# First version of a hand-synchronised GRU scan over 64 steps with a residual add, using split float32r matmuls and per-engine loops

A Trainium2 kernel in raw Bass, reviewed for correctness before it was run.

## The reference

~~~python
import numpy as np
import jax
import jax.numpy as jnp
def _softmax(x, axis=-1):
    return jax.nn.softmax(x, axis=axis)
def _gelu(x):
    return jax.nn.gelu(x, approximate=True)
def _silu(x):
    return jax.nn.silu(x)
def _sigmoid(x):
    return jax.nn.sigmoid(x)
def _layernorm(x, axis=-1, eps=1e-05):
    m = jnp.mean(x, axis=axis, keepdims=True)
    v = jnp.var(x, axis=axis, keepdims=True)
    return (x - m) / jnp.sqrt(v + eps)
def _scatter_add(tgt, idx, src, axis=0):
    return tgt.at[idx].add(src)
def _segment_sum(src, seg, n):
    return jax.ops.segment_sum(src, seg, n)
kernel_name = 'mk_cond_resid_d1_seqx_r4_83507a'
def setup_inputs(seed: int=0):
    np.random.seed(seed)
    _w = jnp.asarray
    def _rec_inputs():
        import jax
        import jax.numpy as jnp
        _rk = jax.random.key(seed)
        x = -1.394e-06 + 0.9999 * jax.random.normal(jax.random.fold_in(_rk, 1), (128, 64, 512), jnp.float32)
        _lenS = 64 - jax.random.randint(jax.random.fold_in(_rk, 7), (128,), 0, max(1, 64 // 4) + 1, jnp.int32)
        _lenS2 = 64 - jax.random.randint(jax.random.fold_in(_rk, 8), (128,), 0, max(1, 64 // 4) + 1, jnp.int32)
        cond_2048 = -0.00499425 + 1.0058 * jax.random.normal(jax.random.fold_in(_rk, 11), (128, 512), jnp.float32)
        return (x, cond_2048)
    x, cond_2048 = _rec_inputs()
    def _L0_cond_setup():
        import jax, jax.numpy as jnp
        import numpy as np
        B, T, D = (16, 128, 512)
        key = jax.random.key(seed)
        k0, k1, k2, k3 = jax.random.split(key, 4)
        scale = 1.0 / np.sqrt(D)
        return {'initial_state': jax.random.normal(k0, (B, D), jnp.float32), 'inputs': jax.random.normal(k1, (B, T, D), jnp.float32), 'W_ih': jax.random.normal(k2, (D, 3 * D), jnp.float32) * scale, 'W_hh': jax.random.normal(k3, (D, 3 * D), jnp.float32) * scale, 'b_ih': jnp.zeros((3 * D,), jnp.float32), 'b_hh': jnp.zeros((3 * D,), jnp.float32)}
    _L0_cond_all = _L0_cond_setup()
    _L0_cond_in = {k: v for k, v in _L0_cond_all.items() if k in ('W_ih', 'W_hh', 'b_ih', 'b_hh')}
    del _L0_cond_all
    return {'x': x, 'cond_2048': cond_2048, 'L0_cond_W_ih': _L0_cond_in['W_ih'], 'L0_cond_W_hh': _L0_cond_in['W_hh'], 'L0_cond_b_ih': _L0_cond_in['b_ih'], 'L0_cond_b_hh': _L0_cond_in['b_hh']}
def reference(x, cond_2048, L0_cond_W_ih, L0_cond_W_hh, L0_cond_b_ih, L0_cond_b_hh):
    import jax
    import jax.numpy as jnp
    def _L0_cond_ref(initial_state, inputs, W_ih, W_hh, b_ih, b_hh):
        import jax, jax.numpy as jnp
        import numpy as np
        B, T, D = (16, 128, 512)
        def cell(h, x):
            gi = x @ W_ih + b_ih
            gh = h @ W_hh + b_hh
            i_r, i_z, i_n = jnp.split(gi, 3, axis=-1)
            h_r, h_z, h_n = jnp.split(gh, 3, axis=-1)
            r = jax.nn.sigmoid(i_r + h_r)
            z = jax.nn.sigmoid(i_z + h_z)
            n = jnp.tanh(i_n + r * h_n)
            h_new = (1.0 - z) * n + z * h
            return (h_new, h_new)
        xs = jnp.swapaxes(inputs, 0, 1)
        _, hs = jax.lax.scan(cell, initial_state, xs)
        return jnp.swapaxes(hs, 0, 1)
    x = x + _L0_cond_ref(cond_2048, x, L0_cond_W_ih, L0_cond_W_hh, L0_cond_b_ih, L0_cond_b_hh)
    return x
_drawn_inputs = setup_inputs
def setup_inputs(seed=0):
    import zlib
    import numpy as np
    out = dict(_drawn_inputs(seed))
    spreads = {'L0_cond_b_ih': (0.0, 0.1), 'L0_cond_b_hh': (0.0, 0.1)}
    factors = {}
    for name, (base, spread) in spreads.items():
        noise = np.random.default_rng([zlib.crc32(name.encode()), seed]).standard_normal(out[name].shape)
        drawn = base * np.exp(spread * noise) if base else spread * noise
        out[name] = jnp.asarray(drawn.astype(out[name].dtype))
    for name, factor in factors.items():
        out[name] = (out[name] * factor).astype(out[name].dtype)
    return out
~~~

## The kernel

A first version; none has passed the check yet.

The kernel keeps both GRU weight matrices resident in SBUF and splits weights, inputs and state into a rounded float32r part and its remainder. Three fast matmuls per chunk then give nearly fp32 precision. The input products for step t+1 are issued while the vector and scalar engines finish step t, and r and z accumulate input and state products in the same PSUM bank. The state is transposed on the tensor engine once per step. That transpose feeds both the next step's matmuls and the residual output, which is stored in transposed layout. Each engine but Pool runs a first block of four steps, a hardware loop over 14 blocks and a last block, ordered by monotone semaphores.

~~~python
from contextlib import ExitStack
import concourse.bass as bass
from concourse import mybir
P = 128
UNROLL = 4
GATE_R, GATE_Z, GATE_N = range(3)
LOAD_ORDER = (GATE_R, GATE_Z, GATE_N)
STATE_ORDER = (GATE_R, GATE_N, GATE_Z)
def build(nc, x_t, cond, w_ih, w_hh, b_ih, b_hh, out_t):
    f32 = mybir.dt.float32
    f32r = mybir.dt.float32r
    ALU = mybir.AluOpType
    ACT = mybir.ActivationFunctionType
    T = x_t.shape[0]
    D = cond.shape[1]
    C = D // P
    G = w_ih.shape[1] // D
    HALF = D // 2
    HC = C // 2
    TURNS = T // UNROLL
    LAST_BLOCK = T - UNROLL
    assert T % UNROLL == 0 and TURNS >= 3 and cond.shape[0] == P
    with ExitStack() as ctx:
        def sb(name, shape, dt=f32):
            return ctx.enter_context(nc.sbuf_tensor(name, shape, dt))
        def bank(name):
            return ctx.enter_context(nc.psum_tensor(name, [P, D], f32))
        def sem(name):
            return ctx.enter_context(nc.semaphore(name))
        wi_raw = sb("wi_raw", [P, G, C, D])
        wi_hi = sb("wi_hi", [P, G, C, D], f32r)
        wi_lo = sb("wi_lo", [P, G, C, D], f32r)
        wh_raw = sb("wh_raw", [P, G, C, D])
        wh_hi = sb("wh_hi", [P, G, C, D], f32r)
        wh_lo = sb("wh_lo", [P, G, C, D], f32r)
        bi = sb("bi", [P, G * D])
        bh = sb("bh", [P, G * D])
        identity = sb("identity", [P, P])
        x_raw = [sb(f"x_raw{s}", [P, D]) for s in range(UNROLL)]
        x_hi = [sb(f"x_hi{s}", [P, D], f32r) for s in range(2)]
        x_lo = [sb(f"x_lo{s}", [P, D], f32r) for s in range(2)]
        h = [sb(f"h{s}", [P, D]) for s in range(2)]
        hT_hi = sb("hT_hi", [P, D], f32r)
        hT_lo = sb("hT_lo", [P, D], f32r)
        gin = sb("gin", [P, D])
        ghn = sb("ghn", [P, D])
        pre_r = sb("pre_r", [P, D])
        pre_z = sb("pre_z", [P, D])
        r_gate = sb("r_gate", [P, D])
        z_gate = sb("z_gate", [P, D])
        r_ghn = sb("r_ghn", [P, D])
        pre_n = sb("pre_n", [P, D])
        n_gate = sb("n_gate", [P, D])
        h_less_n = sb("h_less_n", [P, D])
        z_part = sb("z_part", [P, D])
        out_sb = [sb(f"out_sb{s}", [P, D]) for s in range(2)]
        ps_r = [bank(f"ps_r{s}") for s in range(2)]
        ps_z = [bank(f"ps_z{s}") for s in range(2)]
        ps_in = bank("ps_in")
        ps_hn = bank("ps_hn")
        ps_hT = ctx.enter_context(nc.psum_tensor("ps_hT", [P, 2, D], f32))
        wi_loaded = [[sem(f"wi_loaded{g}{k}") for k in range(2)] for g in range(G)]
        wh_loaded = [[sem(f"wh_loaded{g}{k}") for k in range(2)] for g in range(G)]
        bias_loaded = sem("bias_loaded")
        cond_loaded = sem("cond_loaded")
        x_loaded = [sem(f"x_loaded{s}") for s in range(UNROLL)]
        out_stored = [sem(f"out_stored{s}") for s in range(2)]
        identity_zeroed = sem("identity_zeroed")
        identity_ready = sem("identity_ready")
        bias_ready = sem("bias_ready")
        w_hi_ready = sem("w_hi_ready")
        w_lo_ready = sem("w_lo_ready")
        x_hi_ready = sem("x_hi_ready")
        x_lo_ready = sem("x_lo_ready")
        in_sum_ready = sem("in_sum_ready")
        r_sum_ready = sem("r_sum_ready")
        hn_sum_ready = sem("hn_sum_ready")
        z_sum_ready = sem("z_sum_ready")
        gin_ready = sem("gin_ready")
        pre_r_ready = sem("pre_r_ready")
        r_ready = sem("r_ready")
        ghn_ready = sem("ghn_ready")
        r_ghn_ready = sem("r_ghn_ready")
        pre_n_ready = sem("pre_n_ready")
        n_ready = sem("n_ready")
        pre_z_ready = sem("pre_z_ready")
        z_ready = sem("z_ready")
        h_less_n_ready = sem("h_less_n_ready")
        z_part_ready = sem("z_part_ready")
        h_ready = sem("h_ready")
        hT_ready = [sem(f"hT_ready{k}") for k in range(2)]
        hT_hi_ready = [sem(f"hT_hi_ready{k}") for k in range(2)]
        hT_lo_ready = [sem(f"hT_lo_ready{k}") for k in range(2)]
        out_ready = sem("out_ready")
        halves = [slice(0, HALF), slice(HALF, D)]
        pieces = [(wi_raw, wi_hi, wi_lo, wi_loaded, w_ih, g, k) for g in LOAD_ORDER for k in range(2)]
        pieces += [(wh_raw, wh_hi, wh_lo, wh_loaded, w_hh, g, k) for g in STATE_ORDER for k in range(2)]
        w_pieces = {(w is w_hh, g, k): n + 1 for n, (_, _, _, _, w, g, k) in enumerate(pieces)}
        block = ctx.enter_context(nc.Block())
        @block.sync
        def _(sp):
            def load_x(t, u):
                sp.dma_start(x_raw[u][:, :], x_t[bass.ds(t, 1), :, :].rearrange("a p n -> p (a n)")
                             ).then_inc(x_loaded[u], 16)
            def load_piece(raw, hi, lo, loaded, w, g, k):
                rows = w[k * HC * P:(k + 1) * HC * P, g * D:(g + 1) * D]
                sp.dma_start(raw[:, g, k * HC:(k + 1) * HC, :],
                             rows.rearrange("(c p) n -> p c n", p=P)).then_inc(loaded[g][k], 16)
            load_x(0, 0)
            for piece in pieces[:G * 2]:
                load_piece(*piece)
            load_x(1, 1)
            for piece in pieces[G * 2:]:
                load_piece(*piece)
            for u in range(2, UNROLL):
                load_x(u, u)
            def step(t, u, more):
                sp.wait_ge(out_ready, t + 1)
                sp.dma_start(out_t[bass.ds(t, 1), :, :].rearrange("a p n -> p (a n)"), out_sb[u % 2][:, :]
                             ).then_inc(out_stored[u % 2], 16)
                if more:
                    load_x(t + UNROLL, u)
            for u in range(UNROLL):
                step(u, u, True)
            with sp.Fori(1, TURNS - 1) as turn:
                for u in range(UNROLL):
                    step(turn * UNROLL + u, u, True)
            for u in range(UNROLL):
                step(LAST_BLOCK + u, u, False)
            for s in range(2):
                sp.wait_ge(out_stored[s], 16 * (T // 2))
        @block.tensor
        def _(pe):
            def products(out, a_hi, a_lo, w_hi, w_lo, g, c, first, last):
                rows = slice(c * P, (c + 1) * P)
                nc.tensor.matmul(out[:, :], a_hi[:, rows], w_hi[:, g, c, :], start=first, stop=False)
                nc.tensor.matmul(out[:, :], a_hi[:, rows], w_lo[:, g, c, :], start=False, stop=False)
                return nc.tensor.matmul(out[:, :], a_lo[:, rows], w_hi[:, g, c, :], start=False, stop=last)
            def input_products(g, out, s, first_step):
                for c in range(C):
                    if first_step and c % HC == 0:
                        pe.wait_ge(w_lo_ready, w_pieces[False, g, c // HC])
                    last = products(out, x_hi[s], x_lo[s], wi_hi, wi_lo, g, c, c == 0, g == GATE_N and c == C - 1)
                return last
            def state_products(g, out, first_step):
                for c in range(C):
                    if first_step and c % HC == 0:
                        pe.wait_ge(w_lo_ready, w_pieces[True, g, c // HC])
                    last = products(out, hT_hi, hT_lo, wh_hi, wh_lo, g, c, g == GATE_N and c == 0, c == C - 1)
                return last
            def transpose_state(s):
                for k in range(2):
                    for c in range(HC):
                        rows = slice((k * HC + c) * P, (k * HC + c + 1) * P)
                        last = nc.tensor.transpose(ps_hT[:, k, c * P:(c + 1) * P], h[s][:, rows], identity[:, :])
                    last.then_inc(hT_ready[k], 1)
            pe.wait_ge(x_hi_ready, 1)
            pe.wait_ge(x_lo_ready, 1)
            input_products(GATE_R, ps_r[0], 0, True)
            input_products(GATE_Z, ps_z[0], 0, True)
            pe.wait_ge(identity_ready, 1)
            pe.wait_ge(cond_loaded, 16)
            transpose_state(1)
            last = input_products(GATE_N, ps_in, 0, True)
            last.then_inc(in_sum_ready, 1)
            def step(t, u, first_step=False, more=True):
                s, nxt = u % 2, (u + 1) % 2
                for n, g in enumerate(STATE_ORDER):
                    if n == 0:
                        pe.wait_ge(hT_lo_ready[0], t + 1)
                        pe.wait_ge(hT_lo_ready[1], t + 1)
                    if g == GATE_N and not first_step:
                        pe.wait_ge(ghn_ready, t)
                    out, ready = {GATE_R: (ps_r[s], r_sum_ready), GATE_Z: (ps_z[s], z_sum_ready),
                                  GATE_N: (ps_hn, hn_sum_ready)}[g]
                    state_products(g, out, first_step).then_inc(ready, 1)
                if more:
                    pe.wait_ge(x_hi_ready, t + 2)
                    pe.wait_ge(x_lo_ready, t + 2)
                    if not first_step:
                        pe.wait_ge(pre_r_ready, t)
                        pe.wait_ge(pre_z_ready, t)
                    input_products(GATE_R, ps_r[nxt], nxt, False)
                    input_products(GATE_Z, ps_z[nxt], nxt, False)
                pe.wait_ge(h_ready, t + 1)
                if not first_step:
                    pe.wait_ge(out_ready, t)
                transpose_state(s)
                if more:
                    pe.wait_ge(gin_ready, t + 1)
                    input_products(GATE_N, ps_in, nxt, False).then_inc(in_sum_ready, 1)
            for u in range(UNROLL):
                step(u, u, first_step=u == 0)
            with pe.Fori(1, TURNS - 1) as turn:
                for u in range(UNROLL):
                    step(turn * UNROLL + u, u)
            for u in range(UNROLL):
                step(LAST_BLOCK + u, u, more=u < UNROLL - 1)
        @block.scalar
        def _(act):
            act.dma_start(h[1][:, :], cond[:, :]).then_inc(cond_loaded, 16)
            act.dma_start(bi[:, :], b_ih.rearrange("(a n) -> a n", a=1).to_broadcast([P, G * D])).then_inc(bias_loaded, 16)
            act.dma_start(bh[:, :], b_hh.rearrange("(a n) -> a n", a=1).to_broadcast([P, G * D])).then_inc(bias_loaded, 16)
            def round_x(block_start, v):
                act.wait_ge(x_loaded[v], block_start * (16 // UNROLL) + 16)
                nc.scalar.activation(x_hi[v % 2][:, :], x_raw[v][:, :], ACT.Copy).then_inc(x_hi_ready, 1)
            def round_state(count):
                for k in range(2):
                    act.wait_ge(hT_ready[k], count)
                    nc.scalar.activation(hT_hi[:, halves[k]], ps_hT[:, k, 0:HALF], ACT.Copy
                                         ).then_inc(hT_hi_ready[k], 1)
            def round_piece(raw, hi, lo, loaded, w, g, k):
                act.wait_ge(loaded[g][k], 16)
                chunks = slice(k * HC, (k + 1) * HC)
                nc.scalar.activation(hi[:, g, chunks, :], raw[:, g, chunks, :], ACT.Copy).then_inc(w_hi_ready, 1)
            round_x(0, 0)
            for piece in pieces[:G * 2]:
                round_piece(*piece)
            round_x(0, 1)
            round_state(1)
            for piece in pieces[G * 2:]:
                round_piece(*piece)
            def step(base, u, more_x=True, more=True):
                t = base + u
                if more_x:
                    act.wait_ge(in_sum_ready, t + 1)
                    ahead = (u + 2) // UNROLL * UNROLL
                    round_x(base + ahead, u + 2 - ahead)
                act.wait_ge(pre_r_ready, t + 1)
                nc.scalar.activation(r_gate[:, :], pre_r[:, :], ACT.Sigmoid).then_inc(r_ready, 1)
                act.wait_ge(pre_n_ready, t + 1)
                nc.scalar.activation(n_gate[:, :], pre_n[:, :], ACT.Tanh).then_inc(n_ready, 1)
                act.wait_ge(pre_z_ready, t + 1)
                nc.scalar.activation(z_gate[:, :], pre_z[:, :], ACT.Sigmoid).then_inc(z_ready, 1)
                if more:
                    round_state(t + 2)
            for u in range(UNROLL):
                step(0, u)
            with act.Fori(1, TURNS - 1) as turn:
                for u in range(UNROLL):
                    step(turn * UNROLL, u)
            for u in range(UNROLL):
                step(LAST_BLOCK, u, more_x=u + 2 < UNROLL, more=u + 1 < UNROLL)
        @block.gpsimd
        def _(pool):
            nc.gpsimd.memset(identity[:, :], 0.0).then_inc(identity_zeroed, 1)
            pool.wait_ge(identity_zeroed, 1)
            nc.gpsimd.affine_select(out=identity[:, :], in_=identity[:, :], compare_op=ALU.not_equal, fill=1.0,
                                    base=0, pattern=[[-1, P]], channel_multiplier=1).then_inc(identity_ready, 1)
            def split_x(t, v):
                pool.wait_ge(x_hi_ready, t + 1)
                nc.gpsimd.tensor_tensor(x_lo[v % 2][:, :], x_raw[v][:, :], x_hi[v % 2][:, :].bitcast(f32),
                                        ALU.subtract).then_inc(x_lo_ready, 1)
            for v in range(UNROLL):
                split_x(v, v)
            with pool.Fori(1, TURNS) as turn:
                for v in range(UNROLL):
                    split_x(turn * UNROLL + v, v)
        @block.vector
        def _(dve):
            def split_piece(n, raw, hi, lo, loaded, w, g, k):
                dve.wait_ge(w_hi_ready, n + 1)
                chunks = slice(k * HC, (k + 1) * HC)
                nc.vector.tensor_tensor(lo[:, g, chunks, :], raw[:, g, chunks, :], hi[:, g, chunks, :].bitcast(f32),
                                        ALU.subtract).then_inc(w_lo_ready, 1)
            def split_state(count):
                for k in range(2):
                    dve.wait_ge(hT_hi_ready[k], count)
                    nc.vector.tensor_tensor(hT_lo[:, halves[k]], ps_hT[:, k, 0:HALF],
                                            hT_hi[:, halves[k]].bitcast(f32), ALU.subtract
                                            ).then_inc(hT_lo_ready[k], 1)
            for n in range(G * 2):
                split_piece(n, *pieces[n])
            split_state(1)
            for n in range(G * 2, 2 * G * 2):
                split_piece(n, *pieces[n])
            dve.wait_ge(bias_loaded, 32)
            nc.vector.tensor_tensor(bi[:, 0:2 * D], bi[:, 0:2 * D], bh[:, 0:2 * D], ALU.add).then_inc(bias_ready, 1)
            dve.wait_ge(bias_ready, 1)
            def columns(g):
                return slice(g * D, (g + 1) * D)
            def step(base, u, first_ring=False, more=True):
                t = base + u
                s, prev = u % 2, (u + 1) % 2
                add, mult, sub = ALU.add, ALU.mult, ALU.subtract
                tt = nc.vector.tensor_tensor
                dve.wait_ge(in_sum_ready, t + 1)
                tt(gin[:, :], ps_in[:, :], bi[:, columns(GATE_N)], add).then_inc(gin_ready, 1)
                dve.wait_ge(r_sum_ready, t + 1)
                tt(pre_r[:, :], ps_r[s][:, :], bi[:, columns(GATE_R)], add).then_inc(pre_r_ready, 1)
                dve.wait_ge(hn_sum_ready, t + 1)
                tt(ghn[:, :], ps_hn[:, :], bh[:, columns(GATE_N)], add).then_inc(ghn_ready, 1)
                dve.wait_ge(ghn_ready, t + 1)
                dve.wait_ge(r_ready, t + 1)
                tt(r_ghn[:, :], r_gate[:, :], ghn[:, :], mult).then_inc(r_ghn_ready, 1)
                dve.wait_ge(r_ghn_ready, t + 1)
                tt(pre_n[:, :], r_ghn[:, :], gin[:, :], add).then_inc(pre_n_ready, 1)
                dve.wait_ge(z_sum_ready, t + 1)
                tt(pre_z[:, :], ps_z[s][:, :], bi[:, columns(GATE_Z)], add).then_inc(pre_z_ready, 1)
                dve.wait_ge(n_ready, t + 1)
                tt(h_less_n[:, :], h[prev][:, :], n_gate[:, :], sub).then_inc(h_less_n_ready, 1)
                dve.wait_ge(h_less_n_ready, t + 1)
                dve.wait_ge(z_ready, t + 1)
                tt(z_part[:, :], z_gate[:, :], h_less_n[:, :], mult).then_inc(z_part_ready, 1)
                dve.wait_ge(z_part_ready, t + 1)
                tt(h[s][:, :], n_gate[:, :], z_part[:, :], add).then_inc(h_ready, 1)
                if more:
                    split_state(t + 2)
                else:
                    for k in range(2):
                        dve.wait_ge(hT_ready[k], t + 2)
                if not (first_ring and u < 2):
                    dve.wait_ge(out_stored[s], base * 8 + u // 2 * 16)
                tt(out_sb[s][:, :].rearrange("p (k n) -> p k n", k=2), ps_hT[:, :, 0:HALF],
                   x_raw[u][:, :].rearrange("p (k n) -> p k n", k=2), add).then_inc(out_ready, 1)
            for u in range(UNROLL):
                step(0, u, first_ring=True)
            with dve.Fori(1, TURNS - 1) as turn:
                for u in range(UNROLL):
                    step(turn * UNROLL, u)
            for u in range(UNROLL):
                step(LAST_BLOCK, u, more=u + 1 < UNROLL)
def kernel(**inputs):
    import numpy as np
    import concourse.bacc as bacc
    from concourse.bass_utils import run_bass_kernel_spmd
    x = np.ascontiguousarray(inputs["x"])
    B, T, D = x.shape
    C = D // P
    arrays = {
        "x_t": np.ascontiguousarray(x.transpose(1, 2, 0).reshape(T, C, P, B).transpose(0, 2, 1, 3)).reshape(T, P, C * B),
        "cond": np.ascontiguousarray(inputs["cond_2048"]),
        "w_ih": np.ascontiguousarray(inputs["L0_cond_W_ih"]),
        "w_hh": np.ascontiguousarray(inputs["L0_cond_W_hh"]),
        "b_ih": np.ascontiguousarray(inputs["L0_cond_b_ih"]),
        "b_hh": np.ascontiguousarray(inputs["L0_cond_b_hh"]),
    }
    nc = bacc.Bacc("TRN2", target_bir_lowering=False, num_devices=1)
    ins = [nc.dram_tensor(name, a.shape, mybir.dt.float32, kind="ExternalInput").ap() for name, a in arrays.items()]
    out = nc.dram_tensor("out_t", (T, P, C * B), mybir.dt.float32, kind="ExternalOutput").ap()
    build(nc, *ins, out)
    got = run_bass_kernel_spmd(nc, [arrays], core_ids=[0]).results[0]["out_t"]
    got = got.reshape(T, P, C, B).transpose(3, 0, 2, 1).reshape(B, T, D)
    return np.ascontiguousarray(got)
~~~

## The check

The check is the build for the chip, then a run in the instruction-level simulator with its race detector on. The run must end, and the outputs must be finite and agree with the reference within bounds. The ways it can end:

A. it passes
B. a data race: two accesses to the same memory (SBUF, PSUM or DRAM) that nothing orders, a PSUM bank conflict among them
C. a semaphore race: a wait that different increments can meet, or an increment or clear that is not ordered with a wait and can change what the wait sees
D. deadlock or hang: instructions wait on each other for ever, whether the build finds the cycle, the simulator stops, or the run times out
E. NaN or inf turns up in an output or on the way
F. wrong values: finite, but they differ from the reference by more than the check allows
G. a read of memory that was never written or still holds another tile's data, or an access out of bounds
H. the build refuses the kernel: no space, an operand or instruction that the hardware rules do not allow, or a check of the builder such as low-precision accumulation
I. the chip stops the program with an error

## The review, before the run

**Space.**
- SBUF per partition: six weight arrays of 24 KiB (144), biases 12, identity 0.5, `x_raw` 8, `x_hi`/`x_lo` 8, `h` 4, `hT_hi`/`hT_lo` 4, eleven temporaries 22, `out_sb` 4. The total is 206.5 KiB. The Trainium skill's "SBUF — State Buffer" gives about 208 KiB usable, so it fits with about 1.5 KiB spare.
- PSUM: 2 + 2 + 1 + 1 banks, plus two for `ps_hT`. Exactly eight.

**`ps_hT`, the most shared buffer.**
- Half k sits alone in bank k, so ACT can read bank 0 while PE transposes into bank 1.
- DVE reads bank k only after `hT_hi_ready[k]`, so after ACT's read. The output add reads both banks after both splits.
- PE rewrites it after `pe.wait_ge(out_ready, t)`. Step 0 skips that wait, but `hT_lo_ready[0]` and `hT_lo_ready[1]` ≥ 1 already cover both earlier readers.
- In the last step ACT does not read it, and DVE waits `hT_ready` ≥ 65. That is one prologue transpose plus 64.

**Other PSUM banks.**
- `ps_r[nxt]` and `ps_z[nxt]` were last read by DVE in step t-1. PE waits `pre_r_ready` and `pre_z_ready` ≥ t.
- `ps_in` is guarded by `gin_ready` ≥ t+1 and `ps_hn` by `ghn_ready` ≥ t.
- r and z start only at the first input product and stop only at the last state product. No other group opens in those banks meanwhile.

**`x_raw`, `x_hi`, `x_lo`.**
- ACT rounds x(t+2) after `in_sum_ready` ≥ t+1. The N products come last of the three gates, so all PE reads of that slot are done. Pool's reads precede `x_lo_ready`, which PE waited on.
- SP reloads `x_raw[u]` after `out_ready` ≥ t+1. That add follows ACT, Pool and PE through `in_sum_ready`.
- `x_loaded` target: block_start·4 + 16 = 16(turn+1). Correct.
- Rounds: 2 + 62 = 64. Pool splits 4 + 15·4 = 64. The last load in the loop is 59+4 = 63, in bounds.

**State and gates.**
- `hT_hi` and `hT_lo` are rewritten only after the new transpose, which PE issues behind the state products that read them.
- `h[s]` is rewritten two steps later. DVE has by then passed `hT_hi_ready`, which follows PE's transpose.
- `cond` reaches DVE through `cond_loaded`, PE, ACT and `hT_hi_ready`.
- `pre_r`, `pre_n` and `pre_z` are safe because DVE waits `r_ready`, `n_ready` and `z_ready` in the same step.
- DVE read-after-write pairs have waits. `gin` to `pre_n` has no direct wait, but `r_ghn_ready` comes from a later DVE instruction.

**Output.** The `out_stored[s]` target `base * 8 + u // 2 * 16` equals 16·(t//2), every earlier store from that slot. The final wait is 512 = 32 stores. No two transfers on one such semaphore overlap.

**Weights.** `w_pieces` numbers 1–6 in load order and 7–12 in state order. ACT and DVE both do six pieces, the first state, then six more. PE transposes after pieces 1–4, so no cycle forms.

**Steady-state deadlock.** PE step t needs only step t-1 products until `h_ready`. ACT's order r, n, z matches DVE's `pre_r`, `pre_n`, `pre_z`. ACT's x(t+2) load needs only the output of step t-2.

**Layout and numerics.**
- `x_t[t][p, c·B+b]` is a valid transposed stationary operand and matches `ps_hT` for the residual. The host inverse permutation is right.
- Gate order is r, z, n. b_hn stays inside r·h_n. n + z(h − n) equals the reference update.
- hi·hi + hi·lo + lo·hi drops only lo·lo.
- Each vector instruction has at most one PSUM input. Pool touches only SBUF.

**Least trust.** The SBUF margin, along with builder acceptance of the dynamic `bass.ds(t, 1)` slices and register-valued waits. No ordering fault was found.

A 0.77, B 0.06, C 0.03, D 0.03, E 0.01, F 0.03, G 0.01, H 0.05, I 0.01

Forecast: A.

## The result

The version passed the check.

## Why

The check passed in the only run shown, and no variant is shown. The slips below are worked out from the code and were not run.

**`ps_hT`.** It is declared `[P, 2, D]`, so each half of the transposed state has a bank of its own and fills only 256 of its 512 columns. ACT can round half 0 while PE transposes into bank 1. Until the last step, DVE touches bank k only after `dve.wait_ge(hT_hi_ready[k], count)`, which follows ACT's read, and the output add spans both banks after both splits. In the last step ACT does not read `ps_hT`, and DVE waits for both `hT_ready` counts instead. Packed as `[P, D]` in one bank, the same waits would let ACT read beside a PE write. The Trainium skill's "PSUM — Partial Sum Buffer" counts that as a collision even at disjoint columns.

**Accumulation.** `state_products` passes `g == GATE_N and c == 0` as its start flag. The r and z state products therefore add to the input products already in `ps_r` and `ps_z`. With `c == 0` for every gate, the first r and z state products would discard the input half.

**`x_hi` and `x_lo`.** ACT overwrites the slot of x(t) with x(t+2) after `act.wait_ge(in_sum_ready, t + 1)`. The prologue gives count 1 for x(0), so count t+1 means that the N products of x(t), the last PE reads of the slot, are done. A target of t would be a race. ACT's previous wait is on the step t-1 transposes, and PE issues the N products of x(t) right after those. Pool is covered too, because it writes `x_lo` only after ACT's `x_hi_ready`.

**`x_raw`.** SP reloads slot u after `sp.wait_ge(out_ready, t + 1)`. The residual add is the slot's last reader. ACT and Pool precede it through `x_lo_ready`, PE and `in_sum_ready`. The rounding target `block_start * (16 // UNROLL) + 16` is 16 per block up to and including the current one.

**`out_sb`.** The target `base * 8 + u // 2 * 16` equals 16·(t//2). At t = 4 it is 32, so stores 0 and 2 have both landed. With `base * 4` it would be 16, and this wait would no longer cover store 2.

**Trip counts.** PE, ACT, DVE and SP run 4 + 14·4 + 4 = 64 steps. Pool runs 4 + 15·4 = 64 splits. ACT rounds 2 + 62 = 64 inputs. `in_sum_ready` reaches 1 + 63 = 64, and each `hT_ready` reaches 1 + 64 = 65, which is the last step's `t + 2`.

**Weights.** `w_pieces` is built by enumerating the same `pieces` list that SP, ACT and DVE walk, so the r, n, z order of the state weights cannot drift from PE's waits.

**Waits that are implied.** Several PE waits repeat an order that already exists. By `h_ready` ≥ t+1, DVE has passed the `gin` add of step t and the output add of step t-1. By `hT_lo_ready` ≥ t+1 it has passed the `ghn`, `pre_r` and `pre_z` adds of step t-1. Dropping one of these waits would probably change nothing.

**Space.** The buffers come to 206.5 KiB per partition, eight PSUM banks and 50 semaphores. The build accepted them.

**Not settled.** The output margin is not shown, nor whether the three-product split is needed to stay within bounds.

## On a chip

The pass leaves open the chip's numbers: float32r rounding and the Sigmoid and Tanh tables feed a 64-step recurrence, and no chip run is shown. The `gin` to `pre_n` order rests on a wait for a later Vector instruction, and "VectorE: DVE Perf Modes" reports that a semaphore or one intervening op removed the stale read on trn2. Every SBUF input of every Vector instruction starts at partition 0 in the code, so that page's different-quadrant hang does not arise.

## The review in hindsight

The forecast was right. What decided it was tracing each reused buffer to its last reader and checking the wait targets with numbers: `16·(t//2)` for `out_stored`, `hT_ready` ≥ 65 at the end, and 64 rounds and 64 splits. It also resolved a Vector pair without a direct wait: "`gin` to `pre_n` has no direct wait, but `r_ghn_ready` comes from a later DVE instruction."

There are two small gaps. It does not mention `bias_loaded`, where two transfers are in flight on one semaphore. That is safe only because `dve.wait_ge(bias_loaded, 32)` asks for the full total. It also did not count semaphores, which come to 50.

Its place of least trust, the 1.5 KiB of spare SBUF and the register-valued slices and waits, was a fair choice. The arithmetic predicted a fit, and the build agreed.

## What to carry to other kernels

In a hand-synchronised loop, name the last reader of every reused buffer and check that the wait's target at a concrete trip counts that reader and not the one before it. When two engines work on different parts of one PSUM tensor at once, check that the parts lie in different banks or different 32-partition quadrants, since disjoint columns are not enough. When several transfers share a semaphore, a wait is sound only if different increments cannot meet it, as when it asks for the full total or when earlier waits keep the transfers from overlapping.
